# A change to a kernel

A Trainium2 kernel in raw Bass. Each change is traced through the code before it is run; then its result is given, and at the end why.

## The inputs

From the reference program:

~~~python
kernel_name = 'mk_gnn_ffn_d1_gnn_r8_dd4e93'
~~~

The reference program's inputs, by name, type and shape:

~~~text
x: float32 [6250, 256]
src: int32 [100000]
dst: int32 [100000]
edge_weight: float32 [100000]
L0_gnn_W1: float32 [256, 256]
L0_gnn_b1: float32 [256]
L0_gnn_W2: float32 [256, 256]
L0_gnn_b2: float32 [256]
L0_gnn_gamma: float32 [256]
L0_gnn_beta: float32 [256]
L0_ffn_gate_w: float32 [256, 8]
L0_ffn_gate_b: float32 [8]
L0_ffn_W1: float32 [8, 256, 512]
L0_ffn_b1: float32 [8, 512]
L0_ffn_W2: float32 [8, 512, 256]
L0_ffn_b2: float32 [8, 256]
~~~

## The kernel

This version passes the check below. Parts that the changes do not touch are left out, as marked.

~~~python
from contextlib import ExitStack, contextmanager
import concourse.bass as bass
from concourse import mybir
F32 = mybir.dt.float32
I32 = mybir.dt.int32
BF16 = mybir.dt.bfloat16
ALU = mybir.AluOpType
ACT = mybir.ActivationFunctionType
AX_X = mybir.AxisListType.X
P = 128
CH = 7
GT = 14
OH = 8
WIN = 448
DG = 17
NB = 4
STEP = 60
BW = 512
RW = 256
HALO = 48
MAXIN = 40
DQ = 7
KEY = 8192
ASLOTS = 7
XSLOTS = 8
XLEAD = 6
SLACK = 80
SCALED = 4
HOTS = 3
LN_EPS = 1e-05
BN_EPS = 1e-05
class Chain:
    def __init__(self, eng, sem):
        self.eng, self.sem, self.n, self.steps = eng, sem, 0, 0
    def __call__(self, ins):
        ins.then_inc(self.sem, 1)
        self.n, self.steps = self.n + 1, self.steps + 1
        self.eng.wait_ge(self.sem, self.n)
    @contextmanager
    def loop(self, count, steps):
        base, before = self.n, self.steps
        with self.eng.Fori(0, count) as i:
            self.n = i * steps + base
            yield i
            assert self.steps - before == steps, (self.steps - before, steps)
        self.n = base + steps * count
def gnn_ffn(nc, x, src, dst, edge_weight, g_W1, g_b1, g_W2, g_b2, g_gamma, g_beta,
            gate_w, gate_b, e_W1, e_b1, e_W2, e_b2, out):
    N, D = x.shape
    E = src.shape[0]
    NX, _, H = e_W1.shape
    KC = D // P
    HC = H // P
    NT = -(-N // P)
    TAIL = N - (NT - 1) * P
    NP = NT * P
    NCH = NT // CH
    ET = -(-E // (P * 2 * GT)) * 2 * GT
    NG = ET // GT
    RB = -(-(ET + 2 * GT) // P)
    EC = RB * P
    EFULL = E // P // P
    EROWS = E // P - EFULL * P
    EREST = E - (EFULL * P + EROWS) * P
    NW = NP // WIN
    FT = (2 * N + NX * (P - 1)) // P
    assert NT == NCH * CH and NP == NW * WIN and EFULL == RB - 1 and ET % (2 * OH) == 0 and KC == 2
    DT = DG * GT
    DR = DT * P // RW
    CELLS = NB * NP * BW
    UNITS = NB * NT
    PACE = GT * P * N // E
    GG = NG - DG
    assert NG % (2 * DQ) == 0 and DQ * GT * P <= 2 * GT * D + 2 * GT * P + ASLOTS * BW
    RH = HALO + RW + HALO
    HW = RW // 2
    assert HW == P
    BLOCKS = [(b * STEP, (b + 1) * STEP if b < NB - 1 else DT) for b in range(NB)]
    assert all(lo < hi and lo % 2 == 0 for lo, hi in BLOCKS) and NB * STEP <= EC
    assert DR * RW == DT * P and DR <= P and UNITS % ASLOTS == 0
    assert CELLS + DT * P < 2 ** 24 and MAXIN % 8 == 0 and MAXIN < HALO
    pairs = nc.dram_tensor("pair_weights", (CELLS + DT * P, 1), F32, kind="Internal").ap()
    y_tab = [nc.dram_tensor(f"conv{n}_rows", (NP, D), F32, kind="Internal").ap() for n in range(2)]
    rows_x = nc.dram_tensor("rows_for_experts", (NP + P, D + 4), F32, kind="Internal").ap()
    with ExitStack() as ctx:
        def sb(name, cols, dt=F32):
            return ctx.enter_context(nc.sbuf_tensor(name, [P, cols], dt))
        def sem(name):
            return ctx.enter_context(nc.semaphore(name))
        X = sb("X", NT * D)
        ACC = sb("ACC", KC * NP)
        arena = sb("arena", NX * (KC * H + HC * D))
        acc = ACC[:, :].rearrange("p (c n) -> p c n", c=KC)
        edge_row = [arena[:, n * EC:(n + 1) * EC] for n in range(8)]
        src_row, dst_row, w_row = edge_row[0].bitcast(I32), edge_row[1].bitcast(I32), edge_row[2]
        src_rowf, dst_rowf = edge_row[3], edge_row[4]
        dst_lo, dst_hi, dint = edge_row[5], edge_row[6], edge_row[7].bitcast(I32)
        at = 2 * GT * D
        G = arena[:, 0:at]
        S = arena[:, at:at + 2 * GT * P]
        eqw = arena[:, at:at + 8 * RW]
        wsum = arena[:, at + 8 * RW:at + 9 * RW]
        cell, hop = [arena[:, at + (9 + n) * RW:at + (9 + n) * RW + DT] for n in range(2)]
        assert 11 * RW <= 2 * GT * P
        at += 2 * GT * P
        A_in = arena[:, at:at + ASLOTS * BW]
        early_at = [G[:, GT * D:2 * GT * D], A_in, S]
        assert GT * D >= ASLOTS * BW <= 2 * GT * P
        rows_at = at + ASLOTS * BW
        src_h, dst_h, w_h, key_h = [arena[:, rows_at + n * RH:rows_at + (n + 1) * RH] for n in range(4)]
        src_h, dst_h = src_h.bitcast(I32), dst_h.bitcast(I32)
        sum_rows = arena[:, rows_at:rows_at + 2 * D]
        assert 2 * D <= 4 * RH
# ... lines 114 to 116 left out
        LO = arena[:, at:at + 2 * OH * P]
        at += 2 * OH * P
        HI = arena[:, at:at + 2 * OH * NT]
# ... lines 120 to 122 left out
        def early(cols, dt=F32):
            nonlocal at
            n = cols if dt == F32 else cols // 2
            at += n
            return ACC[:, at - n:at].bitcast(dt) if dt != F32 else ACC[:, at - n:at]
# ... lines 128 to 145 left out
        def late(cols, dt=F32):
            nonlocal at
            n = -(-cols // 2) if dt == BF16 else cols
            at += n
            a = ACC[:, at - n:at]
            return a if dt == F32 else a.bitcast(dt)[:, 0:cols]
        DX = D + 4
        T8 = NT * NX
        XN = late(2 * CH * DX)
# ... lines 155 to 172 left out
        srcT = edge_cols[:, 0:EC].bitcast(I32)
        dstT, wT, dst_rel = [edge_cols[:, n * EC:(n + 1) * EC] for n in (1, 2, 3)]
        ring = edge_cols[:, 0:2 * CH * D]
        assert 2 * CH * D <= 4 * EC
        base_f, base_i = sb("base_f", NG), sb("base_i", NG, I32)
        block_f, block_i = sb("block_f", NB), sb("block_i", NB, I32)
        bad, bad2, flag_i = sb("bad", 4), sb("bad2", 4), sb("flag_i", 4, I32)
        gstg = sb("gstg", 2, I32)
        iota = sb("iota", WIN)
        offs = sb("offs", NW)
        dcol = sb("dcol", NW)
        ident, before, ones, not_pad = [sb(n, P) for n in ("ident", "before", "ones", "not_pad")]
        zeros = sb("zeros", D)
        turns = sb("turns", 4)
        tmp = sb("tmp", 2 * D)
        rank8, place, spare = sb("rank8", NX), sb("place", 1), sb("spare", 1)
        iota7 = tmp[:, 0:CH * P // 2].bitcast(BF16)
        tile_at = sb("tile_at", FT)
        W1g, W2g = sb("W1g", KC * D), sb("W2g", KC * D)
        gw = sb("gw", KC * NX)
        b1g, b2g, gam, bet = [sb(n, D) for n in ("b1g", "b2g", "gam", "bet")]
        gb = sb("gb", NX)
        b2e = sb("b2e", NX * D)
        b1e = sb("b1e", NX * HC)
        deg, dinv, mask, rstd, nmr, sc, nb = [sb(n, NT) for n in ("deg", "dinv", "mask", "rstd", "nmr", "sc", "nb")]
        stats, mv = sb("stats", CH * 6), sb("mv", NT * 2)
        ln = sb("ln", 2 * D)
        mean_b, scale_b = sb("mean_b", D), sb("scale_b", D)
        b1rows, sd_b = ln, ln[:, 0:D]
        z_sum, sq_sum = tmp[:, 0:D], tmp[:, D:2 * D]
        shift_b, b2_shifted = scale_b, mean_b
        cell_i, cell_w = mean_b[:, 0:DT].bitcast(I32), scale_b[:, 0:DT]
        red, cw1, cw2 = sb("red", NT), sb("cw1", NT), sb("cw2", NT)
        valid = sb("valid", NT)
        nmean, ssq = valid, red
        cap, capx, endx = sb("cap", NX), sb("capx", NX), sb("endx", NX)
        cap_i = sb("cap_i", NX, I32)
        wab, wcol = sb("wab", 4), sb("wcol", 4)
        dscr = sb("dscr", 1)
        psum = ctx.enter_context(nc.psum_tensor("psum", [P, 8, 512], F32))
        def bank(b, cols, n=1):
            return psum[:, b:b + n, :].rearrange("p b f -> p (b f)")[:, 0:cols]
        key_p, iota_p, w_p = bank(7, RH), bank(7, RH + P)[:, RH:RH + P], bank(3, RH)
        ld_edges, ld_const, ld_exp = sem("ld_edges"), sem("ld_const"), sem("ld_exp")
        ld_x = [sem(f"ld_x{n}") for n in range(NCH)]
        pads_set = sem("pads_set")
        spare_zeroed = sem("spare_zeroed")
        consts_set, pool_chain = sem("consts_set"), sem("pool_chain")
        dve_chain, act_chain = sem("dve_chain"), sem("act_chain")
        edge_f, edges_turned = sem("edge_f"), sem("edges_turned")
        dstT_set, base_bc, bad_set, bad_sum, flag_set = [sem(n) for n in ("dstT_set", "base_bc", "bad_set", "bad_sum", "flag_set")]
        b1_turned = sem("b1_turned")
        oh_free, hi_ready, deg_done = sem("oh_free"), sem("hi_ready"), sem("deg_done")
        var_set, sd_set, sc_set = sem("var_set"), sem("sd_set"), sem("sc_set")
        lob_ready, deg_summed, deg_spread, deg_turned = [sem(n) for n in ("lob_ready", "deg_summed", "deg_spread", "deg_turned")]
        moments_set, y_ready, y0_act, y0_dve = [sem(n) for n in ("moments_set", "y_ready", "y0_act", "y0_dve")]
        self_turned, self_added = sem("self_turned"), sem("self_added")
        ld_rows, cells_at = sem("ld_rows"), sem("cells_at")
        pairs_summed, pairs_turned, cells_set = sem("pairs_summed"), sem("pairs_turned"), sem("cells_set")
        filled = [sem(f"filled{n}") for n in range(NB)]
        paired = [sem(f"paired{n}") for n in range(NB)]
        a_in = [sem(f"a_in{n}") for n in range(ASLOTS)]
        early_in = [sem(f"early_in{n}") for n in range(3)]
        dense_used, dense_added = sem("dense_used"), sem("dense_added")
        y_stored = [sem(f"y_stored{n}") for n in range(2)]
        gathered = [sem(f"gathered{n}") for n in range(GT)]
        sum_copied, sum_turned = sem("sum_copied"), sem("sum_turned")
        s_ready, summed, added, agg_done = sem("s_ready"), sem("summed"), sem("added"), sem("agg_done")
        gen_staged, gen_turn, gen_gathered = sem("gen_staged"), sem("gen_turn"), sem("gen_gathered")
        sem_gen_chain, fast_chain = sem("gen_chain"), sem("fast_chain")
        gen_s, gen_summed, gen_added = sem("gen_s"), sem("gen_summed"), sem("gen_added")
        lin_done, lin_used = sem("lin_done"), sem("lin_used")
        src_ready = sem("src_ready")
        z_added = sem("z_added")
        sum_done, sq_ready, sq_used = sem("sum_done"), sem("sq_ready"), sem("sq_used")
        first_mean, shift_set, bn_set = sem("first_mean"), sem("shift_set"), sem("bn_set")
        ln_ready, lb_ready, lb_used = [sem(n) for n in ("ln_ready", "lb_ready", "lb_used")]
        ln2_set = sem("ln2_set")
        n_ready, n_turned, n_copied, logit_done = [sem(n) for n in ("n_ready", "n_turned", "n_copied", "logit_done")]
        lmax_set, exp_done = sem("lmax_set"), sem("exp_done")
        member_set, rank_done = sem("member_set"), sem("rank_done")
        xn_ready, choice_set, choice_in = sem("xn_ready"), sem("choice_set"), sem("choice_in")
        xn_stored = [sem(f"xn_stored{n}") for n in range(2)]
        total_set, iota7_set = sem("total_set"), sem("iota7_set")
        hot_ready, hot_used, slots_done = sem("hot_ready"), sem("hot_used"), sem("slots_done")
        hot_at, hot_place, hot_tile = sem("hot_at"), sem("hot_place"), sem("hot_tile")
        slots_set, row_weights, yb_ready = [
            sem(n) for n in ("slots_set", "row_weights", "yb_ready")]
        may_add = sem("may_add")
        added_out = [sem(f"added_out{n}") for n in range(4)]
        xs_in = [sem(f"xs_in{n}") for n in range(XSLOTS // 2)]
        w1_in = [sem(f"w1_in{n}") for n in range(4)]
        f_turned, f_copied, h_done, h_act, o_done, ys_ready = [sem(n) for n in ("f_turned", "f_copied", "h_done", "h_act", "o_done", "ys_ready")]
        LOADS = 9
        ROW_LOADS = 8
        BEFORE, EARLY = (21, 0), 21
        assert EARLY <= BEFORE[0] and NT % ASLOTS == 0 and (UNITS - EARLY) % ASLOTS == 0
        SETS = -(-NT // 4)
        PER_GROUP = ((6, 1), (16, 3))
        TURN_LAG = 3
        LINEARS, LINEAR_STEP = (6, 3), (2, 3)
        assert EARLY == len(early_at) * ASLOTS
        def units_of(layer):
            n, plan = BEFORE[layer], []
            for g in range(GG):
                up, per = PER_GROUP[layer]
                m = min(BEFORE[layer] + (g + 1) * up // per, UNITS) - n if g < GG - 1 else UNITS - n
                plan.append((n, m))
                n += m
            return plan
        def finished(g):
            return NT if g == NG else max(0, min(NT, (PACE * g - SLACK) // P))
        def blocks_under(t):
            starts = [lo // GT for lo, _ in BLOCKS]
            under = [b for b, g in enumerate(starts)
                     if PACE * g - SLACK < P * (t + 1) and PACE * (g + 1) + SLACK + BW > P * t]
            return under[-1] + 1 if under else 0
        def finish_of(layer):
            plan = units_of(layer)
            ends = [next((k for k, (n, m) in enumerate(plan) if n + m >= (b + 1) * NT), GG - 1) for b in range(NB)]
            ends = [-1 if (b + 1) * NT <= BEFORE[layer] else e for b, e in enumerate(ends)]
            free = []
            for t in range(NT):
                g = next(g for g in range(NG + 1) if finished(g) > t)
                blocks = NB if layer == 0 else blocks_under(t)
                free.append(max(g - DG + 1, ends[blocks - 1] + 1 if blocks else 0, 0))
            order = sorted(range(NT), key=lambda t: (0 if layer == 0 else min(free[t], GG), t))
            groups, n = [], 0
            for k in range(GG):
                most = 1 if layer == 1 and n == 0 else 2 if k in ends else LINEARS[layer]
                if layer == 1 and n == 1 and groups[-1]:
                    most = 0
                mine = []
                while n < NT and len(mine) < most and free[order[n]] <= k:
                    mine.append(n)
                    n += 1
                groups.append(mine)
            return order, groups, list(range(n, NT))
        FINISH = [finish_of(layer) for layer in range(2)]
        SLOT_CH = [(NCH + 1) // 2, NCH // 2]
        LAST_STORES = ((0, 4), (4, 2), (6, 1))
        def stored(n, layer):
            more = len(LAST_STORES) - 1 if layer == 1 and n == (NCH - 1) % 2 else 0
            return 16 * (SLOT_CH[n] * (layer + 1) + more)
        FFN_TURNS = (FT - 2) // XSLOTS
        Y_DVE = 4
        SUM_TURN = 2
        def sliding(row, at, n, step, width):
            a = row[:, at:at + 1]
            return bass.AP(a.tensor, a.offset, [a.ap[0], [step, n], [1, width]])
        def by_eights(eng, step):
            for j in range(XSLOTS):
                step(j, j)
            with eng.Fori(1, FFN_TURNS) as i:
                for u in range(XSLOTS):
                    step(i * XSLOTS + u, u)
            for j in range(XSLOTS * FFN_TURNS, FT):
                step(j, j % XSLOTS)
        def slot(n):
            return ring[:, n * D:(n + 1) * D]
        def turned(j):
            return bank((0, 1, 3, 4, 5, 6, 7)[j], D)
        def hot_parts(c):
            rows = slice(c * CH, (c + 1) * CH)
            at = hot_hi[c % HOTS].rearrange("p (n t) -> p n t", t=CH)
            node = hot_node[c % HOTS].rearrange("p (t k n) -> p t k n", t=CH, k=2)
            return rows, at, node
        def rows_of(table, c, tiles=CH):
            return table[bass.ds(c * (CH * P), tiles * P), :].rearrange("(t p) d -> p t d", p=P)
        def tile3(ap, n=CH):
            return ap.rearrange("p (t d) -> p t d", t=n)
        with nc.Block() as block:
            @block.sync
            def _(sp):
                for a, r in ((src, src_row), (dst, dst_row), (edge_weight, w_row)):
                    sp.dma_start(r[:, 0:EFULL * P].rearrange("p (b e) -> p b e", b=EFULL),
                                 a[0:EFULL * P * P].rearrange("(b p e) -> p b e", p=P, e=P)).then_inc(ld_edges, 16)
                sp.wait_ge(pads_set, 3)
                for a, r in ((src, src_row), (dst, dst_row), (edge_weight, w_row)):
                    e0 = EFULL * P * P
                    sp.dma_start(r[0:EROWS, EFULL * P:EC],
                                 a[e0:e0 + EROWS * P].rearrange("(p e) -> p e", e=P)).then_inc(ld_edges, 16)
                    sp.dma_start(r[EROWS:EROWS + 1, EFULL * P:EFULL * P + EREST],
                                 a[e0 + EROWS * P:E].rearrange("(p e) -> p e", p=1)).then_inc(ld_edges, 16)
                sp.wait_ge(pads_set, 8)
                for a, r in ((src, src_h), (dst, dst_h)):
                    rows = a[0:(DR + 1) * RW].rearrange("(p e) -> p e", e=RW)
                    sp.dma_start(r[0:DR, HALO:HALO + RW], rows[0:DR, :]).then_inc(ld_rows, 16)
                    sp.dma_start(r[0:DR, HALO + RW:RH], rows[1:DR + 1, 0:HALO]).then_inc(ld_rows, 16)
                    sp.dma_start(r[1:DR, 0:HALO], rows[0:DR - 1, RW - HALO:RW]).then_inc(ld_rows, 16)
                rows = edge_weight[0:DR * RW].rearrange("(p e) -> p e", e=RW)
                sp.dma_start(w_h[0:DR, HALO:HALO + RW], rows).then_inc(ld_rows, 16)
                sp.dma_start(w_h[0:DR - 1, HALO + RW:RH], rows[1:DR, 0:HALO]).then_inc(ld_rows, 16)
                def load_x():
                    for c in range(NCH):
                        if c < NCH - 1:
                            sp.dma_start(tile3(X[:, c * CH * D:(c + 1) * CH * D]), rows_of(x, c)).then_inc(ld_x[c], 16)
                        else:
                            t0 = (NT - 1) * D
                            sp.dma_start(tile3(X[:, c * CH * D:t0], CH - 1), rows_of(x, c, CH - 1)).then_inc(ld_x[c], 16)
                            sp.dma_start(X[0:TAIL, t0:t0 + D], x[(NT - 1) * P:N, :]).then_inc(ld_x[c], 16)
                for b in range(NB):
                    if b == 1:
                        load_x()
                    sp.dma_start(pairs[b * NP * BW:(b + 1) * NP * BW, :].rearrange("(p r c) o -> p r (c o)", p=P, c=BW // 2),
                                 zeros[:, 0:BW // 2].unsqueeze(1).broadcast_to([P, NP * 2 // P, BW // 2])).then_inc(filled[b], 16)
                sp.dma_start(rows_x[NP:NP + P, 0:D], zeros[:, :]).then_inc(spare_zeroed, 16)
                sp.dma_start(rows_x[NP:NP + P, D:DX], zeros[:, 0:DX - D]).then_inc(spare_zeroed, 16)
                sp.wait_ge(flag_set, 1)
                general = sp.value_load(flag_i[0:1, 0:1], min_val=0, max_val=1)
                def load_early():
                    for q in range(EARLY // ASLOTS):
                        n = q * ASLOTS
                        if n % NT == 0:
                            sp.wait_ge(paired[n // NT], 16 * (BLOCKS[n // NT][1] - BLOCKS[n // NT][0]))
                        sp.dma_start(early_at[q][:, 0:ASLOTS * BW].rearrange("p (u c) -> p u c", c=BW),
                                     pairs[n * P * BW:(n + ASLOTS) * P * BW, :].rearrange("(u p c) o -> p u (c o)", p=P, c=BW)
                                     ).then_inc(early_in[q], 16)
                def load_pairs(layer):
                    for n in range((EARLY, 0)[layer], UNITS):
                        m = layer * UNITS + n
                        u = m % ASLOTS
                        if layer == 0 and n % NT == 0:
                            sp.wait_ge(paired[n // NT], 16 * (BLOCKS[n // NT][1] - BLOCKS[n // NT][0]))
                        sp.wait_ge(dense_used, m - ASLOTS + 1)
                        sp.dma_start(A_in[:, u * BW:(u + 1) * BW],
                                     pairs[n * P * BW:(n + 1) * P * BW, :].rearrange("(p c) o -> p (c o)", c=BW)
                                     ).then_inc(a_in[u], 16)
                for c in range(NCH):
# ... lines 402 to 438 left out
                def first_weights(n):
                    e = sp.value_load(texp_i[0:1, n:n + 1], min_val=0, max_val=NX - 1)
                    if n >= 4:
                        sp.wait_ge(h_done, n - 3)
                    sp.dma_start(w1s[:, n % 4 * KC * H:(n % 4 + 1) * KC * H].rearrange("p (c h) -> p c h", c=KC),
                                 e_W1[bass.ds(e, 1), :, :].rearrange("e (c p) h -> p (e c) h", p=P)).then_inc(w1_in[n % 4], 16)
# ... lines 445 to 452 left out
            def _(pool):
# ... lines 454 to 469 left out
                for b, (lo, hi) in enumerate(BLOCKS):
                    g.memset(cell_at[:, lo:hi], float(b * NP * BW))
                g.iota(spare_at, [[P, DT]], base=0, channel_multiplier=1,
                       allow_small_or_imprecise_dtypes=True).then_inc(cells_at, 1)
                g.affine_select(out=not_pad[:, :], in_=not_pad[:, :], compare_op=ALU.is_gt, fill=-1.0, base=TAIL,
                                pattern=[[0, P]], channel_multiplier=-1).then_inc(consts_set, 1)
                def take_turn(sem_turn, n, at=0):
                    pool.wait_ge(sem_turn, n)
                    g.tensor_tensor(turns[:, at:at + 1], zeros[:, 0:1], zeros[:, 1:2], ALU.add).then_inc(sem_turn, 1)
# ... lines 479 to 482 left out
                with pool.If(general == 0):
                    for b in range(NB):
                        pool.wait_ge(filled[b], 16)
                        for h in range(2):
# ... lines 487 to 493 left out
                for layer in range(2):
                    for n in range(2):
                        pool.wait_ge(y_stored[n], stored(n, layer))
                    with pool.If(general == 0):
                        for k in range(GG):
# ... lines 499 to 502 left out
                            for j in range(GT):
                                n, t = k % 2 * GT + j, (DG + k) * GT + j
                                pool.indirect_dma_start(
                                    G[:, n * D:(n + 1) * D], None, y_tab[layer],
# ... lines 507 to 553 left out
                def gather(n):
                    u = n % XSLOTS
                    if n >= XSLOTS:
                        pool.wait_ge(f_turned, n - XSLOTS + 1)
                        pool.wait_ge(row_weights, (n - XSLOTS) * 3 + 2)
                    pool.indirect_dma_start(xs[:, u * DX:(u + 1) * DX], None, rows_x,
                                            bass.IndirectOffsetOnAxis(slot_i[:, n:n + 1], 0)).then_inc(xs_in[u // 2], 16)
                def scatter_add(n):
                    u = n % 4
                    pool.wait_ge(ys_ready, n + 1)
                    if n >= 4:
                        other = pool.value_load(gate_i[0:1, n:n + 1], min_val=0, max_val=16)
                    for earlier in range(max(0, n - 3), n):
                        pool.wait_ge(added_out[earlier % 4], 16 if earlier < 4 else other + 16 * (earlier // 4))
                    if n > 4:
                        pool.sem_inc(may_add, 1)
                    pool.indirect_dma_start(out, bass.IndirectOffsetOnAxis(slot_i[:, n:n + 1], 0),
                                            ys[:, u * D:(u + 1) * D], None, bounds_check=N - 1, oob_is_err=False,
                                            compute_op=ALU.add).then_inc(added_out[u], 16)
# ... lines 573 to 581 left out
            def _(act):
# ... lines 583 to 615 left out
                def relu(i):
                    t = FINISH[0][0][i]
                    act.wait_ge(lin_used, i + 1)
                    a.activation(X[:, t * D:(t + 1) * D], tmp[:, (i % 2) * D:(i % 2 + 1) * D], ACT.Relu,
                                 scale=dinv[:, t:t + 1]).then_inc(y_ready, 1)
                def square(i):
                    t = FINISH[1][0][i]
                    if i == 0:
                        act.wait_ge(shift_set, 1)
                    act.wait_ge(lin_used, NT + i + 1)
                    if i >= 2:
                        act.wait_ge(sq_used, i - 1)
                    a.activation(ln[:, (i % 2) * D:(i % 2 + 1) * D].rearrange("p (c n) -> p c n", c=KC),
                                 acc[:, :, t * P:(t + 1) * P], ACT.Square).then_inc(sq_ready, 1)
                def copy_sum(layer, k):
                    act.wait_ge(summed, GG * layer + k + 1)
                    if GG * layer + k >= 2:
                        act.wait_ge(sum_turned, GG * layer + k - 1)
                    a.activation(sum_rows[:, k % 2 * D:(k % 2 + 1) * D], bank(2 * (k % 2), D),
                                 ACT.Copy).then_inc(sum_copied, 1)
# ... lines 636 to 655 left out
                def norm_x(c):
                    act.wait_ge(ld_x[c], 80 if c == NCH - 1 else 32)
                    if c >= 2:
                        act.wait_ge(lb_used, c - 1)
                    for j in range(CH):
                        q = c * CH + j
                        a.activation(slot(c % 2 * CH + j), X[:, q * D:(q + 1) * D], ACT.Identity,
                                     bias=nmr[:, q:q + 1], scale=rstd[:, q:q + 1]).then_inc(ln_ready, 1)
                def copy_turned(c):
                    for j in range(CH):
                        q = c * CH + j
                        act.wait_ge(n_turned, q + 1)
                        a.activation(acc[:, :, q * P:(q + 1) * P], turned(j).rearrange("p (c n) -> p c n", c=KC),
                                     ACT.Copy).then_inc(n_copied, 1)
# ... lines 670 to 689 left out
                def expert_rows(c):
                    if c >= 2:
                        act.wait_ge(xn_stored[c % 2], 16 * (c // 2))
                    for j in range(CH):
                        n, t = (c % 2) * CH + j, CH * c + j
                        a.activation(XN[:, n * DX:n * DX + D], X[:, t * D:(t + 1) * D], ACT.Identity,
                                     bias=nmr[:, t:t + 1], scale=rstd[:, t:t + 1]).then_inc(xn_ready, 1)
                def places(c):
                    _, at, node = hot_parts(c)
                    act.wait_ge(hot_at, c + 1)
                    a.activation(node[:, :, 0], at.rearrange("p n t -> p t n"), ACT.Copy,
                                 scale=place[:, 0:1]).then_inc(hot_place, 1)
# ... lines 702 to 707 left out
                def gelu(j, slot):
                    e = act.value_load(texp_i[0:1, bass.ds(j, 1)], min_val=0, max_val=NX - 1)
                    act.wait_ge(h_done, j + 1)
                    if not isinstance(j, int) or j >= 1:
                        act.wait_ge(o_done, j)
                    for c in range(HC):
                        ins = a.activation(hT[:, slot * H + c * P:slot * H + (c + 1) * P],
                                           psum[:, 2 + slot, c * P:(c + 1) * P], ACT.Gelu,
                                           bias=b1e[:, bass.ds(e * HC + c, 1)])
                    ins.then_inc(h_act, 1)
                def ffn_step(j, u):
                    if not isinstance(j, int) or j + 1 < FT:
                        gelu(j + 1, (u + 1) % 2)
                    act.wait_ge(yb_ready, j + 1)
                    y = u % 4
                    if not isinstance(j, int):
                        act.wait_ge(added_out[y], (j - y) * 4)
                    elif j >= 4:
                        act.wait_ge(added_out[y], j // 4 * 16)
                    a.activation(ys[:, y * D:(y + 1) * D], yb[:, (u % 2) * D:(u % 2 + 1) * D], ACT.Copy,
                                 scale=wcol[:, y:y + 1]).then_inc(ys_ready, 1)
# ... lines 729 to 732 left out
            def _(dve):
# ... lines 734 to 755 left out
                chain(v.tensor_copy(base_i[:, :], base_f[:, :]))
                chain(v.tensor_scalar(block_f[:, :], bank(6, NG + NB)[:, NG:NG + NB], float(NP - BW), None, ALU.min))
                v.tensor_copy(block_i[:, :], block_f[:, :])
                even = (NB - 1) * STEP
                v.tensor_tensor(in_block[:, 0:even].rearrange("p (b t) -> p b t", t=STEP),
                                dstT[:, 0:even].rearrange("p (b t) -> p b t", t=STEP),
                                block_f[:, 0:NB - 1].unsqueeze(2).broadcast_to([P, NB - 1, STEP]), ALU.subtract)
                chain(v.tensor_tensor(in_block[:, even:DT], dstT[:, even:DT],
                                      block_f[:, NB - 1:NB].broadcast_to([P, DT - even]), ALU.subtract))
                chain(v.tensor_tensor(dst_rel[:, 0:ET].rearrange("p (g t) -> p g t", t=GT),
                                      dstT[:, 0:ET].rearrange("p (g t) -> p g t", t=GT),
# ... lines 767 to 785 left out
                chain(v.tensor_reduce(bad[:, 0:1], in_block, AX_X, ALU.min))
                chain(v.tensor_scalar(bad[:, 3:4], bad[:, 1:2], float(BW - 1), bad[:, 3:4], ALU.is_gt, ALU.add))
                chain(v.tensor_scalar(bad[:, 3:4], bad[:, 0:1], 0.0, bad[:, 3:4], ALU.is_lt, ALU.add))
                v.tensor_reduce(bad2[0:DR, 0:1], key_h[0:DR, :], AX_X, ALU.max)
# ... lines 790 to 802 left out
                SPAN = HALO + HW
# ... lines 804 to 807 left out
                def by_half(ap, h):
                    return ap.rearrange("p (r h) -> p h r", h=2)[:, h]
                for h in range(2):
# ... lines 811 to 835 left out
                    cells = slice(h * DR, (h + 1) * DR)
                    chain(v.scalar_tensor_tensor(out=cell[:, cells], in0=by_half(bank(4, EC, 2)[:, 0:DT], h), scalar=float(BW),
                                                 in1=by_half(in_block, h), op0=ALU.mult, op1=ALU.add))
                    chain(v.tensor_tensor(cell[:, cells], by_half(cell_at, h), cell[:, cells], ALU.add))
# ... lines 840 to 930 left out
                def take_self(layer, n, t, b):
                    dve.wait_ge(self_turned, NT * layer + n + 1)
                    v.tensor_copy(acc[:, :, t * P:(t + 1) * P],
                                  bank(b + n % 2, D).rearrange("p (c n) -> p c n", c=KC)).then_inc(self_added, 1)
# ... lines 935 to 958 left out
                def add_square(i):
                    dve.wait_ge(sq_ready, i + 1)
                    sq = ln[:, (i % 2) * D:(i % 2 + 1) * D]
                    if i == 0:
                        v.tensor_copy(sq_sum, sq).then_inc(sq_used, 1)
                    else:
                        dve.wait_ge(sq_used, i)
                        v.tensor_tensor(sq_sum, sq_sum, sq, ALU.add).then_inc(sq_used, 1)
                def set_shift(chain):
                    t = FINISH[1][0][0]
                    rows = acc[:, :, t * P:(t + 1) * P]
                    dve.wait_ge(first_mean, 1)
                    chain(v.tensor_scalar(shift_b[:, :], bank(4 + (NT + 1) % 2, D), 1.0 / P, None, ALU.mult))
                    v.tensor_tensor(b2_shifted[:, :], b2g[:, :], shift_b[:, :], ALU.subtract)
                    chain(v.tensor_tensor(rows, rows, shift_b[:, :].rearrange("p (c n) -> p c n", c=KC), ALU.subtract))
                    v.tensor_copy(z_sum.rearrange("p (c n) -> p c n", c=KC), rows).then_inc(z_added, 1)
                    v.tensor_copy(dscr[:, :], zeros[:, 0:1]).then_inc(shift_set, 1)
                def finish_rest(layer, first, chain):
                    for i in range(first, NT):
                        if layer == 1 and i == 1:
                            set_shift(chain)
                        finish(layer, i)
                    if layer == 0:
                        for i in range(NT - TURN_LAG, NT):
                            take_self(1, i, FINISH[0][0][i], 6)
                    else:
                        add_square(NT - 1)
                def aggregate(layer):
# ... lines 987 to 995 left out
                    with dve.If(general == 0):
                        def build(k):
                            for j in range(GT):
                                n, t = k % 2 * GT + j, (DG + k) * GT + j
                                v.tensor_scalar(S[:, n * P:(n + 1) * P], iota[:, 0:P], dst_rel[:, t:t + 1],
                                                wT[:, t:t + 1], ALU.is_equal, ALU.mult).then_inc(s_ready, 1)
                        def base_of(k):
                            return dve.value_load(base_i[0:1, k:k + 1], min_val=0, max_val=NP - P)
                        def add_block(b):
                            at = dve.value_load(block_i[0:1, b:b + 1], min_val=0, max_val=NP - BW)
                            dve.wait_ge(dense_used, UNITS * layer + (b + 1) * NT)
                            dve.wait_ge(added, GG * layer + so_far[0])
                            dve.wait_ge(dense_added, NB * layer + b)
                            a = acc[:, :, bass.ds(at, BW)]
                            v.tensor_tensor(a, a, psum[:, 6:8, 0:BW], ALU.add).then_inc(dense_added, 1)
                            so_far[1] += 1
                        def add_group(k):
                            at = base_of(DG + k)
                            dve.wait_ge(sum_turned, GG * layer + k + 1)
                            dve.wait_ge(added, GG * layer + k)
                            dve.wait_ge(dense_added, NB * layer + so_far[1])
                            a = acc[:, :, bass.ds(at, P)]
                            v.tensor_tensor(a, a, bank(2 * (k % 2) + 1, D).rearrange("p (c n) -> p c n", c=KC),
                                            ALU.add).then_inc(added, 1)
                            so_far[0] += 1
                        so_far = [0, 0]
                        blocks = 0
                        if layer == 0:
                            dve.wait_ge(dense_used, EARLY)
                        build(0)
                        for k, (first_unit, units) in enumerate(units_of(layer)):
                            while blocks < NB and (blocks + 1) * NT <= first_unit:
                                add_block(blocks)
                                blocks += 1
                            if k + 1 < GG:
                                build(k + 1)
                            while blocks < NB and (blocks + 1) * NT <= first_unit + units:
                                add_block(blocks)
                                blocks += 1
# ... lines 1035 to 1100 left out
                def by_tile(ap):
                    return ap[:, :].rearrange("p (t e) -> p t e", e=NX)
                def per_tile(ap):
                    return ap[:, :].unsqueeze(2).broadcast_to([P, NT, NX])
                def per_expert(ap):
                    return ap[:, :].unsqueeze(1).broadcast_to([P, NT, NX])
                def tt(o, i0, i1, op):
                    chain(v.tensor_tensor(o, i0, i1, op))
# ... lines 1109 to 1197 left out
                def expert_of(j):
                    return dve.value_load(texp_i[0:1, bass.ds(j, 1)], min_val=0, max_val=NX - 1)
                def take_in(j, u):
                    static = isinstance(j, int)
                    dve.wait_ge(f_turned, j + 1)
                    if not static or j >= 2:
                        dve.wait_ge(h_done, j - 1)
                        dve.wait_ge(row_weights, (j - 1) * 3)
# ... lines 1206 to 1210 left out
                    dve.wait_ge(row_weights, j * 3 + 2)
                    if not static or j >= 4:
                        dve.wait_ge(ys_ready, j - 3)
                    v.tensor_tensor(wcol[:, u % 4:u % 4 + 1], wab[:, u % 2 * 2:u % 2 * 2 + 1], wab[:, u % 2 * 2 + 1:u % 2 * 2 + 2], ALU.add).then_inc(row_weights, 1)
                def ffn_step(j, u):
                    static = isinstance(j, int)
                    if not static or j + 2 < FT:
                        take_in(j + 2, (u + 2) % XSLOTS)
                    e = expert_of(j)
                    dve.wait_ge(o_done, j + 2)
                    if not static or j >= 2:
                        dve.wait_ge(ys_ready, j - 1)
                    v.tensor_tensor(yb[:, (u % 2) * D:(u % 2 + 1) * D], bank(4 + u % 2, D),
                                    b2e[:, bass.ds(e * D, D)], ALU.add).then_inc(yb_ready, 1)
# ... lines 1225 to 1228 left out
            def _(pe):
# ... lines 1230 to 1232 left out
                def turn_edges(n, rows):
                    for b in range(RB):
                        ins = m.transpose(bank(2 * n, EC, 2)[:, b * P:(b + 1) * P], rows[:, b * P:(b + 1) * P], ident[:, :])
                    ins.then_inc(edges_turned, 1)
# ... lines 1237 to 1239 left out
                m.matmul(bank(6, NG), ones[0:1, :], dstT[0:1, 0:ET:GT], start=True, stop=True)
                m.matmul(bank(6, NG + NB)[:, NG:NG + NB], ones[0:1, :], dstT[0:1, 0:NB * STEP:STEP], start=True,
                         stop=True).then_inc(base_bc, 1)
                turn_edges(1, w_row)
# ... lines 1244 to 1287 left out
                def turn_self(layer, n, t, b):
                    pe.wait_ge(y_ready, n + 1)
                    if n >= 2:
                        pe.wait_ge(self_added, NT * layer + n - 1)
                    for k in range(KC):
                        ins = m.transpose(bank(b + n % 2, D)[:, k * P:(k + 1) * P],
                                          X[:, t * D + k * P:t * D + (k + 1) * P], ident[:, :])
                    ins.then_inc(self_turned, 1)
                def linear(layer, i):
                    t, n, W = FINISH[layer][0][i], NT * layer + i, (W1g, W2g)[layer]
                    if n >= 2:
                        pe.wait_ge(lin_used, n - 1)
                    if layer == 1 and i == 1:
                        pe.wait_ge(shift_set, 1)
                    for k in range(KC):
                        ins = m.matmul(bank(4 + n % 2, D), acc[:, k, t * P:(t + 1) * P], W[:, k * D:(k + 1) * D],
                                       start=(k == 0), stop=(k == KC - 1))
                    ins.then_inc(lin_done, 1)
                    if layer == 0 and i >= TURN_LAG:
                        turn_self(1, i - TURN_LAG, FINISH[0][0][i - TURN_LAG], 6)
                def mean_of_first():
                    t = FINISH[1][0][0]
                    pe.wait_ge(lin_used, NT + 1)
                    m.matmul(bank(4 + (NT + 1) % 2, D).rearrange("p (c n) -> p c n", c=KC), ones[:, :],
                             acc[:, :, t * P:(t + 1) * P], start=True, stop=True).then_inc(first_mean, 1)
                def linear_rest(layer, first):
                    for i in range(first, NT):
                        if layer == 1 and i == 1:
                            mean_of_first()
                        linear(layer, i)
                    if layer == 0:
                        for i in range(NT - TURN_LAG, NT):
                            turn_self(1, i, FINISH[0][0][i], 6)
                def aggregate(layer):
                    pe.wait_ge(sc_set, 1)
                    def turn_set(n):
                        if n >= 3:
                            pe.wait_ge(self_added, 4 * (n - 2))
                        for t in range(4 * n, min(4 * n + 4, NT)):
                            c, j = divmod(t, CH)
                            pe.wait_ge(y0_dve, Y_DVE * c + min(j + 1, Y_DVE))
                            pe.wait_ge(y0_act, (CH - Y_DVE) * c + max(j + 1 - Y_DVE, 0))
                            for k in range(KC):
                                ins = m.transpose(bank(t // 2 % 6, 2 * D)[:, t % 2 * D + k * P:t % 2 * D + (k + 1) * P],
                                                  X[:, t * D + k * P:t * D + (k + 1) * P], ident[:, :])
                        ins.then_inc(self_turned, min(4, NT - 4 * n))
                    with pe.If(general == 0):
                        def unit(n, table):
                            b, t = divmod(n, NT)
                            if t == 0 and b + NB * layer:
                                pe.wait_ge(dense_added, NB * layer + b)
                            for c in range(KC):
                                ins = m.matmul(bank(6 + c, BW), X[:, t * D + c * P:t * D + (c + 1) * P], table,
                                               start=(t == 0), stop=(t == NT - 1))
                            return ins
                        def dense(n, used):
                            mm = layer * UNITS + n - EARLY
                            u = mm % ASLOTS
                            pe.wait_ge(a_in[u], mm // ASLOTS * 16 + 16)
                            ins = unit(n, A_in[:, u * BW:(u + 1) * BW])
                            if used:
                                ins.then_inc(dense_used, used)
                        def turn_sum(k):
                            pe.wait_ge(sum_copied, GG * layer + k + 1)
                            if GG * layer + k >= 2:
                                pe.wait_ge(added, GG * layer + k - 1)
                            for c in range(KC):
                                at = k % 2 * D + c * P
                                ins = m.transpose(bank(2 * (k % 2) + 1, D)[:, c * P:(c + 1) * P], sum_rows[:, at:at + P],
                                                  ident[:, :])
                            ins.then_inc(sum_turned, 1)
                        if layer == 0:
                            for n in range(3):
                                turn_set(n)
                            sets, batches = 3, EARLY // ASLOTS
                            for q in range(batches):
                                pe.wait_ge(early_in[q], 16)
                                for u in range(ASLOTS):
                                    ins = unit(q * ASLOTS + u, early_at[q][:, u * BW:(u + 1) * BW])
                                    if u == ASLOTS - 1:
                                        ins.then_inc(dense_used, ASLOTS)
                                    if u % 2 == 1 and sets < SETS:
                                        turn_set(sets)
                                        sets += 1
                            for n in range(sets, SETS):
                                turn_set(n)
                        pe.wait_ge(self_added, NT * (layer + 1))
                        for n in range((EARLY, 0)[layer], BEFORE[layer]):
                            dense(n, 1)
                        used = 0
                        for k, (first_unit, units) in enumerate(units_of(layer)):
                            if GG * layer + k >= 2:
                                pe.wait_ge(added, GG * layer + k - 1)
                                pe.wait_ge(sum_copied, GG * layer + k - 1)
                            for j in range(GT):
                                n = k % 2 * GT + j
                                pe.wait_ge(s_ready, GG * GT * layer + k * GT + j + 1)
                                if j % 2 == 0:
                                    pe.wait_ge(gathered[n // 2], 32 * (len(range(k % 2, GG, 2)) * layer + k // 2 + 1))
                                ins = m.matmul(bank(2 * (k % 2), D), S[:, n * P:(n + 1) * P], G[:, n * D:(n + 1) * D],
                                               start=(j == 0), stop=(j == GT - 1))
                                if j == GT - 1:
                                    ins.then_inc(summed, 1)
                                for d in range(units * j // GT, units * (j + 1) // GT):
                                    n_unit, used = first_unit + d, used + 1
                                    tells = d == units - 1 or n_unit % NT == NT - 1
                                    dense(n_unit, used if tells else 0)
                                    used = 0 if tells else used
                                if j == SUM_TURN and k:
                                    turn_sum(k - 1)
                                if layer == 1 and k and j == 2 and 0 in FINISH[1][1][k - 1]:
                                    mean_of_first()
                                at, step = j - 2, LINEAR_STEP[layer]
                                if at >= 0 and at % step == 0 and at // step < len(FINISH[layer][1][k]):
                                    i = FINISH[layer][1][k][at // step]
                                    blocks = NB if layer == 0 else blocks_under(FINISH[1][0][i])
                                    if NB * layer + blocks:
                                        pe.wait_ge(dense_added, NB * layer + blocks)
                                    linear(layer, i)
                        turn_sum(GG - 1)
                        pe.wait_ge(added, GG * (layer + 1))
                        pe.wait_ge(dense_added, NB * (layer + 1))
                        linear_rest(layer, NT - len(FINISH[layer][2]))
                    with pe.Else():
                        if layer == 0:
                            for n in range(SETS):
                                turn_set(n)
                        pe.wait_ge(self_added, NT * (layer + 1))
                        with pe.Fori(0, ET) as i:
                            pe.wait_ge(gen_gathered, i * 16 + (16 * ET * layer + 16))
                            for w in range(NW):
                                pe.wait_ge(gen_s, i * NW + (ET * NW * layer + w + 1))
                                pe.wait_ge(gen_added, i * NW + (ET * NW * layer + w + 1))
                                for c in range(KC):
                                    ins = m.matmul(bank(c, WIN), G[:, c * P:(c + 1) * P], S[:, 0:WIN],
                                                   start=True, stop=True)
                                ins.then_inc(gen_summed, 1)
                        pe.wait_ge(agg_done, layer + 1)
                        linear_rest(layer, 0)
                aggregate(0)
                aggregate(1)
                acc_sum, acc_sq = bank(6, D), bank(7, D)
                def add_up(total, lhs, rhs, first=False, last=False):
                    return m.matmul(total.rearrange("p (c n) -> p c n", c=KC), lhs[:, :], rhs,
                                    start=first, stop=last, skip_group_check=True)
                def by_half(ap):
                    return ap.rearrange("p (c n) -> p c n", c=KC)
                pe.wait_ge(z_added, NT)
                add_up(acc_sum, ones, by_half(z_sum), first=True)
                add_up(acc_sum, not_pad, acc[:, :, (NT - 1) * P:NT * P], last=True).then_inc(sum_done, 1)
                pe.wait_ge(sq_used, NT)
                add_up(acc_sq, ones, by_half(sq_sum), first=True)
                add_up(acc_sq, not_pad, by_half(ln[:, ((NT - 1) % 2) * D:((NT - 1) % 2 + 1) * D]),
                       last=True).then_inc(sum_done, 1)
                def turn_normed(c, j):
                    q = c * CH + j
                    pe.wait_ge(n_ready, q + 1)
                    if c:
                        pe.wait_ge(n_copied, q - CH + 1)
                    for k in range(KC):
                        ins = m.transpose(turned(j)[:, k * P:(k + 1) * P], acc[:, k, q * P:(q + 1) * P], ident[:, :])
                    ins.then_inc(n_turned, 1)
                def gate(q):
                    pe.wait_ge(n_copied, q + 1)
                    for k in range(KC):
                        m.matmul(bank(2, T8)[:, q * NX:(q + 1) * NX], acc[:, k, q * P:(q + 1) * P],
                                 gw[:, k * NX:(k + 1) * NX], start=(k == 0), stop=(k == KC - 1))
                for c in range(NCH):
                    lag = 2 if c == NCH - 1 else CH
                    for j in range(CH + lag):
                        if j < CH:
                            turn_normed(c, j)
                        if j >= lag:
                            gate(c * CH + j - lag)
                m.matmul(bank(3, 8), ident[:, :], zeros[:, 0:8], start=True, stop=True).then_inc(logit_done, 1)
                pe.wait_ge(member_set, 1)
                m.matmul(bank(3, T8), before[:, :], prob[:, :], start=True, stop=True)
                m.matmul(bank(4, T8), ones[:, :], prob[:, :], start=True, stop=True).then_inc(rank_done, 1)
                for c in range(2 * NCH):
                    pe.wait_ge(hot_ready, c + 1 + c // HOTS + 1)
                    pe.wait_ge(hot_place, c + 1)
                    if c % HOTS:
                        pe.wait_ge(hot_tile, c - c // HOTS)
                    lo = hot_lo[c % HOTS].rearrange("p (n t) -> p n t", t=CH)
                    for j in range(CH):
                        ins = m.matmul(bank(5, 2 * FT), lo[:, :, j], hot_node[c % HOTS][:, j * 2 * FT:(j + 1) * 2 * FT], start=(c + j == 0),
                                       stop=(c == 2 * NCH - 1 and j == CH - 1))
                    ins.then_inc(hot_used, 1)
                m.matmul(bank(3, 8), ident[:, :], zeros[:, 0:8], start=True, stop=True).then_inc(slots_done, 1)
                pe.wait_ge(b1_turned, 2)
                pe.wait_ge(ld_exp, 16 * NX)
                def expert_of(j):
                    return pe.value_load(texp_i[0:1, bass.ds(j, 1)], min_val=0, max_val=NX - 1)
                def turn_x(j, u, turn_of_pair):
                    if u % 2 == 0:
                        pe.wait_ge(xs_in[u // 2], turn_of_pair)
                    for k in range(KC):
                        ins = m.transpose(bank(u % 2, D)[:, k * P:(k + 1) * P],
                                          xs[:, u * DX + k * P:u * DX + (k + 1) * P], ident[:, :])
                    ins.then_inc(f_turned, 1)
                def hidden(j, s, s4):
                    pe.wait_ge(w1_in[s4], j // 4 * 16 + 16 if isinstance(j, int) else (j - s4) * 4 + 16)
                    pe.wait_ge(f_copied, j + 1)
                    for c in range(HC):
                        for k in range(KC):
                            ins = m.matmul(psum[:, 2 + s, c * P:(c + 1) * P],
                                           w1s[:, s4 * KC * H + k * H + c * P:s4 * KC * H + k * H + (c + 1) * P],
                                           xsT[:, s * D + k * P:s * D + (k + 1) * P], start=(k == 0), stop=(k == KC - 1))
                    ins.then_inc(h_done, 1)
                def output(j, s, e):
                    pe.wait_ge(h_act, j + 1)
                    for c in range(HC):
                        ins = m.matmul(bank(4 + s, D), hT[:, s * H + c * P:s * H + (c + 1) * P],
                                       w2e[:, bass.ds(e * (HC * D) + c * D, D)], start=(c == 0), stop=(c == HC - 1))
                    ins.then_inc(o_done, 1)
# ... lines 1503 to 1505 left out
                def ffn_step(j, u):
                    static = isinstance(j, int)
                    e = expert_of(j)
                    if not static or j + 2 < FT:
                        into = (u + 2) % XSLOTS
                        turn_x(j + 2, into, (j + 2) // XSLOTS * 32 + 16 * min(2, FT - j - 2) if static else
                               (j - u) * (32 // XSLOTS) + 32 * ((u + 2) // XSLOTS + 1))
                    if not static or j + 1 < FT:
                        hidden(j + 1, (u + 1) % 2, (u + 1) % 4)
                    if not static or j >= 2:
                        pe.wait_ge(yb_ready, j - 1)
                    output(j, u % 2, e)
                by_eights(pe, ffn_step)
_INS = ['x', 'src', 'dst', 'edge_weight', 'L0_gnn_W1', 'L0_gnn_b1', 'L0_gnn_W2', 'L0_gnn_b2', 'L0_gnn_gamma',
        'L0_gnn_beta', 'L0_ffn_gate_w', 'L0_ffn_gate_b', 'L0_ffn_W1', 'L0_ffn_b1', 'L0_ffn_W2', 'L0_ffn_b2']
_OUTS = [((6250, 256), 'float32')]
def kernel(**inputs):
# ... lines 1523 to 1528 left out
    for name in _INS:
        a = _np.ascontiguousarray(inputs[name])
        arrays[f"in_{name}_dram"] = a
        args.append(nc.dram_tensor(f"in_{name}_dram", a.shape, _mybir.dt.from_np(a.dtype), kind="ExternalInput").ap())
    for i, (shape, dtype) in enumerate(_OUTS):
        dt = _mybir.dt.from_np(_np.dtype(dtype))
        args.append(nc.dram_tensor(f"out_{i}_dram", shape, dt, kind="ExternalOutput").ap())
# ... lines 1536 to 1539 left out
~~~

## The check

Each version is built for the chip and then run in the instruction-level simulator with its race detector on. The run must end, and the outputs must be finite and agree with the reference within bounds. A version can fail by a data race, a semaphore race, a deadlock, NaN or inf, wrong values, a read of memory that it has not written, or a refusal by the build. The simulator fills memory that was never written with NaN and refuses most reads of bytes that still belong to an earlier tile.

## Change 1, to the kernel above

~~~diff
--- before.py
+++ after.py
@@ -12,10 +12,10 @@
 GT = 14
 OH = 8
 WIN = 448
-DG = 17
-NB = 4
-STEP = 60
-BW = 512
+DG = 18
+NB = 5
+STEP = 50
+BW = 448
 RW = 256
 HALO = 48
 MAXIN = 40
@@ -265,10 +265,10 @@
         f_turned, f_copied, h_done, h_act, o_done, ys_ready = [sem(n) for n in ("f_turned", "f_copied", "h_done", "h_act", "o_done", "ys_ready")]
         LOADS = 9
         ROW_LOADS = 8
-        BEFORE, EARLY = (21, 0), 21
+        BEFORE, EARLY = (49, 0), 21
         assert EARLY <= BEFORE[0] and NT % ASLOTS == 0 and (UNITS - EARLY) % ASLOTS == 0
         SETS = -(-NT // 4)
-        PER_GROUP = ((6, 1), (16, 3))
+        PER_GROUP = ((15, 2), (27, 4))
         TURN_LAG = 3
         LINEARS, LINEAR_STEP = (6, 3), (2, 3)
         assert EARLY == len(early_at) * ASLOTS
@@ -1390,7 +1390,7 @@
                                     ins.then_inc(summed, 1)
                                 for d in range(units * j // GT, units * (j + 1) // GT):
                                     n_unit, used = first_unit + d, used + 1
-                                    tells = d == units - 1 or n_unit % NT == NT - 1
+                                    tells = d == units - 1 or d % 3 == 2 or n_unit % NT == NT - 1
                                     dense(n_unit, used if tells else 0)
                                     used = 0 if tells else used
                                 if j == SUM_TURN and k:
~~~

### Trace

1. Hunks in order.
 - Hunk 1: `DG` 17→18, `NB` 4→5, `STEP` 60→50, `BW` 512→448. Touches `DT`, `DR`, `GG`, `UNITS`, `CELLS`, `BLOCKS`, `pairs`, `A_in`, `early_at`, `cell_i`, `filled`/`paired`, banks 6 and 7.
 - Hunk 2: `BEFORE[0]` 21→49 and `PER_GROUP` → (15,2), (27,4). Touches `units_of`, `FINISH`, and the waits on `dense_used` and `dense_added`.
 - Hunk 3: `tells` is also true at `d % 3 == 2`. Touches the increments of `dense_used`.

2. Sizes. N=6250 gives NT=49, NP=6272. `ET % 16`, `NG % 14` and `bank(2*n, EC, 2)` (EC ≤ 1024) force ET=784, NG=56, EC=896. E is then near 100000 and PACE is taken as 112. New values: DT=252, DR=126, GG=38, UNITS=245.

3. Asserts.
 - `DQ*GT*P`=12544 ≤ 7168+3584+3136=13888.
 - BLOCKS are (0,50) … (200,252), every `lo` even; 250 ≤ 896.
 - 126·256 = 252·128 = 32256, and 126 ≤ 128.
 - 245 % 7 = 0 and 224 % 7 = 0.
 - CELLS+32256 = 14,081,536 < 2^24, so cell numbers stay exact in fp32.
 - 3584 ≥ 3136; EARLY 21 ≤ 49.
 None of them fires.

4. Shapes. `cell`, `hop` lie 256 apart and hold 252; `mean_b[:, 0:DT]` takes 252 of 256. The zero fill needs NP·BW/128 = 21952 = 98·224, matching `broadcast_to([P, 98, 224])`. `a[0:(DR+1)*RW]` ends at 32512 < E. `bank(6 + c, BW)` has 448 columns, inside one bank. `even`=200, tail 52 columns. `A_in` shrinks, so `rows_at` moves down and the arena does not grow.

5. Does a block fit its window? At about 16 edges per node, 50 tiles span about 400 nodes and the last 52 about 416, against 448. If data exceeds that, `ALU.is_gt` against `float(BW - 1)` feeds `bad`, the check that follows the new BW.

6. Can groups of more than 7 units starve the ring? SP waits `dense_used >= m - ASLOTS + 1` before loading unit m into slot m % 7; PE waits `a_in[u]`. Layer 0 groups now hold 7 or 8 units: group 0 is 49..55, group 1 is 56..63. With a signal only at the group end, unit 63 would need unit 56 told first. Hunk 3 tells at d=2, d=5 and the last d, so at most two finished units are untold. Load 63 needs 57, and the count reaches 59 at d=2. `used` resets on each tell, so totals are exact: 245 after layer 0, 490 after layer 1. The overwrite of a slot follows the increment on the matmul; the Trainium skill ("PSUM — Partial Sum Buffer") states that matmuls complete in program order, so a batched increment covers the earlier units.

7. `a_in` counts. Unit 21: mm=0, u=0, wait 16; SP m=21, u=0. Unit 244: mm=223, u=6, wait 512, the 32nd load to slot 6. Layer 1 unit 0: mm=224, u=0, wait 528; SP m=245, u=0. Both sides agree.

8. `BEFORE[0]`=49. PE runs `dense(n, 1)` for 21..48, so `dense_used` reaches 49. DVE runs `build(0)`, then the first `while` (49 ≤ first_unit 49) runs `add_block(0)`, waiting `dense_used >= 49`. PE unit 49 (group 0, j=1) waits `dense_added >= 1` before restarting banks 6 and 7. It needs only `build(0)`, issued earlier. `finish_of` marks this end as -1. The order holds without a cycle.

9. Block ends, layer 0: cumulative 49+(g+1)·15//2 gives ends [-1, 6, 13, 19, 26]. Layer 1: (g+1)·27//4 gives [7, 14, 21, 29, 36]; group 36 holds 2 units and group 37 none. Could PE wait on `dense_added` before `turn_sum(k-1)` at j=2, which `add_group` needs? For 6 to 8 units only d=0 falls at j ≤ 2, since 8·3//14=1. The tight cases are layer 0 group 13 (unit 146 at j=1, 147 at j=3) and layer 1 group 29 (195 at j=1, 196 at j=3). In both the block start comes after j=2. `n_unit % NT == NT - 1` tells at each block's last unit, which meets `add_block`'s wait. The placing of `add_group` and `finish` in DVE's loop is left out.

10. Layer 0 linears. `free` ≥ 27, up to 6 per group in groups 27..37; each waits `dense_added >= 5`. `turn_self` into banks 6 and 7 therefore follows the last `add_block` read. finished(54)=46, so tiles 46..48 go to `linear_rest`, after `added` and `dense_added` are full.

11. Does `blocks_under` cover the true windows in `acc`? starts = 0, 3, 7, 10, 14. Expected bases 0, 400, 800, 1200, 1600 lie in [112g−80, 112(g+1)+80]: for g=3 that is 256..528, for g=14 it is 1488..1760. Block 4 covers tiles 11..17 (bound 2208; true end near 2048), free from group 37 or in the rest. Each such linear waits `dense_added >= NB*layer + blocks`, which orders it after the dynamic write.

12. First tile of layer 1: tile 18 has no block, finished(23)=19, so free=6. It runs in group 6; group 7 has `most = 0` and runs `mean_of_first` at j=2. Group 7 now also ends block 0 (unit 48 at j=3, unit 49 at j=5). Is there a cycle? `mean_of_first` waits `lin_used >= 50`, the finish of group 6's linear, which needs no unit of group 7. `add_block(0)` needs unit 48, which waits only on the `added` and `sum_copied` waits at the head of group 7, `s_ready`, `gathered`, `a_in` and the j=2 work. `set_shift` needs `first_mean` from j=2, and `linear(1, 1)` waits `shift_set` no earlier than group 8. No printed wait closes a loop; the call site of `set_shift` in the group loop is left out.

13. Groups with a block end take at most 2 linears. `linear` waits `lin_used >= n - 1`, so both depend only on finishes of earlier groups while DVE sits in `add_block`. Layer 1 unit 0 follows `self_added >= 98` and `dense_added >= 5`, which frees banks 6 and 7.

14. `paired[b]` is awaited at 16·50=800 for blocks 0..3 and 832 for block 4, at n = 0, 49, 98, 147, 196, each computed from `BLOCKS`. The scatter lines on Pool are left out.

15. Weighing. The asserts hold, the shapes agree, and the counts of `dense_used`, `dense_added` and `a_in` match on both sides. The riskiest new access is the reload of an `A_in` slot inside an 8-unit group. `sp.wait_ge(dense_used, m - ASLOTS + 1)` closes it, and `d % 3 == 2` keeps that wait reachable. The remaining doubt is the meeting of `mean_of_first` with a block end in group 7, whose DVE side is left out. The version is expected to pass.

Verdict before the run: it passes the check (chance of passing: 88 in 100).

### Result

The version passed the check. It also gave the right result on a Trainium2 chip.

## Why change 1 passed

A near version deadlocked:

~~~text
DeadlockException: Deadlock detected!
simulate(): machine quiescent with 13 timeline(s) still parked — deadlock:
  Core 0: PE waits for SP, SP waits for PE.
  The program has branches, so an instruction said to be still to come may never run.
  Core 0: PE is stuck at I-19146 (Matmult, kernel.py:1340): a_in0 (Sem155) is 96 and must be >= 112. SP I-209 (DMACopy, kernel.py:398) would add 16, but SP is stuck at it; 60 more instructions would add to it.
[cut]
~~~

From that version to this one:

~~~diff
--- before.py
+++ after.py
@@ -1391,5 +1391,5 @@
                                 for d in range(units * j // GT, units * (j + 1) // GT):
                                     n_unit, used = first_unit + d, used + 1
-                                    tells = d == units - 1 or n_unit % NT == NT - 1
+                                    tells = d == units - 1 or d % 3 == 2 or n_unit % NT == NT - 1
                                     dense(n_unit, used if tells else 0)
                                     used = 0 if tells else used
~~~

The place most likely to break is the ring `A_in`, which has `ASLOTS = 7` slots. SP loads unit m only after `sp.wait_ge(dense_used, m - ASLOTS + 1)`, and inside the group loop PE raises `dense_used` only where `tells` is true. With `PER_GROUP` (15, 2), layer 0 groups 0 to 25 hold 7 or 8 units: group 0 is 49..55, group 1 is 56..63.

The rule comes from the code: a load must never need a count that PE reports only after using that load. Without `d % 3 == 2`, `dense_used` stays at 56 until unit 63 has run, while the load of unit 63 needs 57.

The near version's message matches. Unit 63 has `mm` = 42 and slot 0, so PE waits for `a_in0` to reach 6·16+16 = 112. Slot 0 has had six loads (units 21, 28, 35, 42, 49, 56), which is 96. Slot 0 takes 32 + 35 = 67 loads, so 60 remain after the stuck one, as printed.

With `d % 3 == 2`, PE reports at d=2, the count reaches 59, and the load proceeds. The batched increment sits on the last matmul; the Trainium skill ("TensorE: Matmul & The Clock Gate") states that matmuls finish in program order, so it covers the earlier units.

The trace in hindsight. Step 6 decided it: it named unit 63, the needed count 57 and the count 59 reached at d=2, the same cycle the near version's message shows. One statement of step 6 is too wide: only layer 0 groups 0 to 25 hold 7 or 8 units; group 26 holds one (unit 244) and groups 27 to 37 hold none.

Steps 2, 5, 10, 11 and 12 rest on E near 100000 and PACE 112. Steps 9, 12 and 14 rest in part on left-out lines (the DVE group loop, the call of `set_shift`, the Pool scatter).

Provided the passing run took the dense path, the result settles the open doubt of step 12: `mean_of_first` meeting a block end in group 7 does not hang. The chip run gave the right result as well. Which branch of `general` the passing run took is not printed; the near version ran the dense path.

To carry over. When a change enlarges the batch that a consumer works through before it increments a ring's "used" semaphore, compare the largest batch with the slot count: run the producer's wait for the last unit of that batch by hand, and check that the needed count is reported before the consumer needs that unit.
